# A change to a kernel

A Trainium2 kernel in raw Bass. Each change is traced through the code before it is run; then its result is given, and at the end why.

## The inputs

The reference program's inputs, by name, type and shape:

~~~text
L0_attn_hidden_states: float32 [16, 256, 128]
L0_attn_Wq: float32 [128, 128]
L0_attn_Wk: float32 [128, 128]
L0_attn_Wv: float32 [128, 128]
L0_attn_conv_q: float32 [128, 4]
L0_attn_conv_k: float32 [128, 4]
L0_attn_conv_v: float32 [128, 4]
L0_attn_Wb: float32 [4, 128]
L0_attn_Wmix: float32 [4, 128]
L0_attn_norm_w: float32 [32]
L0_attn_Wo: float32 [128, 128]
L0_ffn_Wq: float32 [128, 128]
L0_ffn_bq: float32 [128]
L0_ffn_Wk: float32 [128, 128]
L0_ffn_bk: float32 [128]
L0_ffn_Wv: float32 [128, 128]
L0_ffn_bv: float32 [128]
L0_ffn_Wo: float32 [128, 128]
L0_ffn_bo: float32 [128]
L0_ffn_gW: float32 [128, 8]
L0_ffn_gb: float32 [8]
L0_ffn_W1: float32 [8, 128, 256]
L0_ffn_b1: float32 [8, 256]
L0_ffn_W2: float32 [8, 256, 128]
L0_ffn_b2: float32 [8, 128]
L0_ffn_ln1_g: float32 [128]
L0_ffn_ln1_b: float32 [128]
L0_ffn_ln2_g: float32 [128]
L0_ffn_ln2_b: float32 [128]
L1_attn_w_in: float32 [128, 512]
L1_attn_conv_w: float32 [256, 1, 4]
L1_attn_conv_b: float32 [256]
L1_attn_w_B: float32 [256, 16]
L1_attn_w_C: float32 [16, 256]
L1_attn_w_out: float32 [256, 128]
L1_ffn_Wg: float32 [8, 128]
L1_ffn_W1: float32 [8, 256, 128]
L1_ffn_W2: float32 [8, 128, 256]
L1_ffn_W3: float32 [8, 256, 128]
L2_attn_w1: float32 [128, 128]
L2_attn_w2: float32 [128, 128]
L2_attn_v: float32 [128, 1]
L2_ffn_centroids: float32 [8, 128]
L2_ffn_ln_g: float32 [128]
L2_ffn_ln_b: float32 [128]
L2_ffn_w1: float32 [8, 128, 512]
L2_ffn_b1: float32 [8, 512]
L2_ffn_w2: float32 [8, 512, 128]
L2_ffn_b2: float32 [8, 128]
L3_attn_pos_embed: float32 [4, 256, 128]
L3_attn_W_Q: float32 [16, 128, 64]
L3_attn_b_Q: float32 [16, 64]
L3_attn_W_K: float32 [16, 128, 64]
L3_attn_b_K: float32 [16, 64]
L3_attn_W_V: float32 [16, 128, 64]
L3_attn_b_V: float32 [16, 64]
L3_attn_W_O: float32 [16, 64, 128]
L3_attn_b_O: float32 [128]
L3_ffn_gate_w: float32 [6, 128]
L3_ffn_gate_b: float32 [6]
L3_ffn_ew1: float32 [6, 128, 128]
L3_ffn_ew2: float32 [6, 128, 128]
L3_ffn_ew3: float32 [6, 128, 128]
L3_ffn_fc1: float32 [128, 128]
L3_ffn_fc2: float32 [128, 128]
L3_ffn_fc3: float32 [128, 128]
~~~

## The kernel

This version passes the check below. Parts that the changes do not touch are left out, as marked.

~~~python
from contextlib import ExitStack, contextmanager
import concourse.bass as bass
import numpy as np
from concourse import mybir
F32 = mybir.dt.float32
BF16 = mybir.dt.bfloat16
I32 = mybir.dt.int32
ALU = mybir.AluOpType
ACT = mybir.ActivationFunctionType
AX = mybir.AxisListType
P = 128
D = 128
BATCH = 16
SEQ = 256
# ... lines 15 to 17 left out
GT = GB * P
# ... lines 19 to 37 left out
        self.engine, self.sem, self.count = engine, sem, 0
# ... lines 39 to 45 left out
    def sb(self, name, shape, dt=F32):
        return self.ctx.enter_context(self.nc.sbuf_tensor(name, shape, dt))
    def psum(self, name, shape, dt=F32):
        return self.ctx.enter_context(self.nc.psum_tensor(name, shape, dt))
def opening(nc, c, m, h, pairs):
    with phase(nc, ["filled", "cut", "zero", "same", "clear", "loaded_sp", "loaded_act"]) as (block, _, sems):
# ... lines 52 to 65 left out
        def _(pool):
# ... lines 67 to 84 left out
            for n in range(CPB):
                part = slice(n * CHUNK, (n + 1) * CHUNK)
# ... lines 87 to 115 left out
ROW = D + 16
# ... lines 117 to 120 left out
        self.xnt = mem.sb("xn_ch", [P, TOK])
# ... lines 122 to 137 left out
        mem = Memory(nc, ctx)
# ... lines 139 to 155 left out
        self.done = self.norm_ready if gain is None else self.gained
# ... lines 157 to 297 left out
        mem = Memory(nc, ctx)
# ... lines 299 to 434 left out
def experts(nc, c, st, name, src_ch, w_tok, n_exp, chunks, func, w1, w2, b1=None, w3=None, b2=None, residual=None, ready=(), spent=(),
# ... lines 436 to 441 left out
    with ExitStack() as ctx:
        mem = Memory(nc, ctx)
# ... lines 444 to 449 left out
        py = [mem.psum(f"{name}_py{k}", [P, GB, D]) for k in range(2)]
# ... lines 451 to 468 left out
        with phase(nc, [name + "_" + n for n in names], GRP // G, spent=list(spent) + (first.sems + second.sems if closing else [])) as (block, i, sems):
# ... lines 470 to 578 left out
            def _(dve):
                def add(x):
# ... lines 581 to 587 left out
                    for j in range(GB):
                        y, now = py[x % 2][:, j, :], acc[:, g, j, :]
# ... lines 590 to 592 left out
                        if e == 0 and biased:
                            now = residual[:, g * GB + j, :]
# ... lines 595 to 684 left out
CHUNK = 32
HEADS = 4
HD = 32
# ... lines 688 to 705 left out
def project(nc, c, st, m, w3, taps, w_gates, fetch, fetched):
# ... lines 707 to 713 left out
    with ExitStack() as ctx:
        mem = Memory(nc, ctx)
# ... lines 716 to 718 left out
        xs = mem.sb("gp_x", [P, 2, GT])
# ... lines 720 to 729 left out
        with nc.allow_non_contiguous_dma(reason="128 biases, one to a partition"), phase(nc, names) as (block, _, sems):
# ... lines 731 to 733 left out
            def turn_of(t, n):
# ... lines 735 to 780 left out
            def _(act):
# ... lines 782 to 785 left out
                def save_triangle(t):
# ... lines 787 to 789 left out
                    for j in range(2):
                        part = slice(j * CHUNK, (j + 1) * CHUNK)
# ... lines 792 to 815 left out
            def _(dve):
# ... lines 817 to 826 left out
                def save_triangle(t):
# ... lines 828 to 830 left out
                    for j in range(2, CPB):
                        part = slice(j * CHUNK, (j + 1) * CHUNK)
# ... lines 833 to 873 left out
def recur(nc, c, st, m, w_o, norm_w, inv, eps, fetch, fetched):
    with ExitStack() as ctx:
        mem = Memory(nc, ctx)
# ... lines 877 to 888 left out
        px = mem.psum("gr_px", [P, SG, P])
        py = mem.psum("gr_py", [P, SG, P])
# ... lines 891 to 897 left out
        with phase(nc, names) as (block, _, sems):
# ... lines 899 to 919 left out
            def _(pe):
                def scores(t, first):
                    for g in range(SG):
                        for h, bank in ((first, px), (first + 1, py)):
                            part = slice(h * HD, (h + 1) * HD)
# ... lines 925 to 932 left out
                def values(t):
                    pe.wait_ge(in_ready, 3 * t + 2)
                    pe.wait_ge(inv_loaded[t % 2], 16 * CPB * (t // 2 + 1))
                    for g in range(SG):
                        for h in range(HEADS):
                            part = slice(h * HD, (h + 1) * HD)
# ... lines 939 to 943 left out
                def keys(t):
                    for g in range(SG):
                        for h in range(HEADS):
                            part = slice(h * HD, (h + 1) * HD)
                            ins = pe.matmul(px[part, g, :], k_in[:, t % 2, g, part], inv[:, t % 2, h, g, :], start=True, stop=True)
                    ins.then_inc(wt_ready, 1)
                def from_state(t):
                    pe.wait_ge(state_saved, CPB * t)
                    pe.wait_ge(wt_saved, t + 1)
                    for g in range(SG):
                        for j in range(CPB):
                            cols = slice(g * P + j * CHUNK, g * P + (j + 1) * CHUNK)
                            ins = pe.matmul(pu[rows(j), g, :], wt[:, cols], state[:, j, g, :], start=False, stop=True,
                                            skip_group_check=True)
                    ins.then_inc(u_ready, 1)
                    pe.wait_ge(o_taken, t)
                    for g in range(SG):
                        for j in range(CPB):
                            pe.matmul(po[rows(j), g, :], by_seq[:, g * CPB + j, t, :], state[:, j, g, :], start=(g == 0), stop=True,
                                      skip_group_check=True)
# ... lines 964 to 970 left out
                def inside(t):
                    pe.wait_ge(u_saved, t + 1)
                    pe.wait_ge(attn_saved, HEADS * (t + 1))
                    for g in range(SG):
                        for h in range(HEADS):
                            part = slice(h * HD, (h + 1) * HD)
# ... lines 977 to 1061 left out
            def _(dve):
# ... lines 1063 to 1076 left out
                def take(t):
                    dve.wait_ge(o_ready, t + 1)
                    now = o[:, t % 2, :, :]
# ... lines 1080 to 1154 left out
        self.wv = mem.sb("l0a_wv", [P, D])
        self.wo = mem.sb("l0a_wo", [P, D])
        self.bq = mem.sb("l0a_bq", [P, quads])
        self.bk = mem.sb("l0a_bk", [P, quads])
        self.bv = mem.sb("l0a_bv", [P, 1])
        self.bo = mem.sb("l0a_bo", [P, D])
# ... lines 1161 to 1172 left out
def layers01(nc, c, st, a, landed, band, gathered, scattered):
    E, F = 8, 256
    U = E * F // P
    with ExitStack() as ctx:
        mem = Memory(nc, ctx)
# ... lines 1178 to 1219 left out
        mem = Memory(nc, ctx)
# ... lines 1221 to 1250 left out
        mem = Memory(nc, ctx)
# ... lines 1252 to 1255 left out
        sent = nc.dram_tensor("l1x_sent", (TOK, D), F32, kind="Internal").ap()
        made = nc.dram_tensor("l1x_made", (TOK, D), F32, kind="Internal").ap()
        layer1(nc, c, st, (w_in, taps, conv_b, w_b, w_c, w_out), next_ready, (w1, w3, w2), ffn, next_ffn_fetched, score, sent, made, band,
               gathered, scattered, landed, [next_fetched, next_ffn_fetched])
def attention16(nc, c, st, m, h, inv, eps, at, fetched, count):
    HEADS, HD, ROW = 16, 8, 32
    QUADS = HEADS // 4
    SCALE = HD ** -0.5
    ALL = BATCH * QUADS
    PAIRS = 2 * ALL
    LAG = 5
    STEPS = 8 * BATCH + 11
    def heads_of(m):
        return (m // 2) // QUADS, (m // 2) % QUADS, (2 * (m % 2), 2 * (m % 2) + 1)
    def jobs(m):
# ... lines 1271 to 1289 left out
    order = [("qk", 0), ("qk", 1)] + [j for m in range(STEPS) for j in jobs(m)]
    x_turn = {j: n for n, j in enumerate(j for j in order if j[0] in ("qk", "turn"))}
    z_turn = {j: n for n, j in enumerate(j for j in order if j[0] not in ("qk", "turn"))}
    with ExitStack() as ctx:
        mem = Memory(nc, ctx)
        wq, wk, wv, wo, bq, bk, bv, bo, v, peak = h.wq, h.wk, h.wv, h.wo, h.bq, h.bk, h.bv, h.bo, h.v, h.peak
# ... lines 1296 to 1305 left out
        px = mem.psum("l0a_px", [P, 2, SEQ])
        pz = mem.psum("l0a_pz", [P, 2, SEQ])
# ... lines 1308 to 1310 left out
        with phase(nc, names, spent=[fetched]) as (block, _, sems):
# ... lines 1312 to 1350 left out
            def _(pe):
                pe.wait_ge(fetched, count)
                def scores(m):
                    here, there = [], []
                    if m < PAIRS:
                        b, s, heads = heads_of(m)
                        pe.wait_ge(px_free, x_turn["qk", m // 2] + 1)
                        if m >= 2:
                            pe.wait_ge(max_ready, m - 1)
# ... lines 1360 to 1362 left out
                    if 0 <= n < PAIRS:
                        b, s, heads = heads_of(n)
                        pe.wait_ge(px_free, x_turn["turn", n // 2] + 1)
                        if n >= 1:
                            pe.wait_ge(exp_ready, n)
                        there = [(t, j, g, k[ROW * g:ROW * g + ROW, b % 2, s, t * P:(t + 1) * P], q[ROW * g:ROW * g + ROW, b % 2, s, :])
                                 for t in range(2) for j, g in enumerate(heads)]
                    for i in range(4):
                        if here:
                            t, j, g, left, right = here[i]
                            ins = pe.matmul(ps[m % 2][:, j, t, :], left, right, start=True, stop=True)
                            if i == 3:
                                ins.then_inc(scores_ready, 1)
# ... lines 1376 to 1380 left out
                def qk(n):
                    if x_turn["qk", n]:
                        pe.wait_ge(px_free, x_turn["qk", n])
# ... lines 1384 to 1386 left out
                    pe.matmul(px[:, 1, :], wk[:, 4 * s:4 * s + 4, :], x, start=True, stop=True).then_inc(px_ready, 1)
                def turn(n):
                    pe.wait_ge(px_free, x_turn["turn", n])
                    pe.wait_ge(max_ready, 2 * n + 2)
# ... lines 1391 to 1394 left out
                def pv(n):
# ... lines 1396 to 1398 left out
                    pe.wait_ge(exp_ready, 2 * n + 2)
# ... lines 1400 to 1421 left out
                def output(b):
                    pe.wait_ge(pz_free, z_turn["out", b])
                    for t in range(2):
                        ins = pe.matmul(pz[:, 0, t * P:(t + 1) * P], zt[:, t * P:(t + 1) * P], wo[:, :], start=True, stop=True)
                    ins.then_inc(pz_ready, 1)
# ... lines 1427 to 1434 left out
            def _(act):
                act.wait_ge(fetched, count)
                def save_q(n):
                    act.wait_ge(px_ready, x_turn["qk", n] + 1)
# ... lines 1439 to 1441 left out
                    act.activation(q[:, (n // QUADS) % 2, s, :], px[:, 0, :], ACT.Identity, bias=bq[:, s:s + 1]).then_inc(q_saved, 1)
                def exp(n):
# ... lines 1444 to 1447 left out
                    act.activation(prob[:, (n // 2) % 2, pair, :, :].rearrange("p g t s -> p g (t s)"),
                                   pst[:, :, :, :].rearrange("p g t s -> p g (t s)"), ACT.Exp, scale=SCALE).then_inc(exp_ready, 1)
                def save_z(n):
                    act.wait_ge(pz_ready, z_turn["pv", n] + 1)
                    act.activation(z[:, n % 2, :], pz[:, 0, :], ACT.Copy).then_inc(pz_free, 1)
# ... lines 1453 to 1456 left out
                def save_flip(b):
                    act.wait_ge(pz_ready, z_turn["flip", b] + 1)
                    act.activation(zt[:, :], pz[:, 0, :], ACT.Identity, bias=bv[:, 0:1]).then_inc(pz_free, 1)
# ... lines 1460 to 1474 left out
            def _(dve):
                dve.wait_ge(fetched, count)
                link = Chain(dve, recip_ready)
                def save_k(n):
                    dve.wait_ge(q_saved, n + 1)
                    if n >= 2 * QUADS:
                        dve.wait_ge(turned_scores_ready, 2 * (n - 2 * QUADS) + 2)
                    s = n % QUADS
                    dve.tensor_scalar(k[:, (n // QUADS) % 2, s, :], px[:, 1, :], bk[:, s:s + 1], None, ALU.add).then_inc(px_free, 1)
                def highest(m):
                    n = m // 2
                    dve.wait_ge(scores_ready, m + 1)
# ... lines 1487 to 1489 left out
                    dve.tensor_reduce(to, ps[m % 2][:, :, :, :], AX.X, ALU.max, negate=True).then_inc(max_ready, 1)
                def add_peak(n):
                    dve.wait_ge(px_ready, x_turn["turn", n] + 1)
                    mine = q[:, (n // QUADS) % 2, n % QUADS, :]
                    dve.tensor_tensor(mine, mine, px[:, 0, :], ALU.add).then_inc(px_free, 1)
# ... lines 1495 to 1502 left out
                def add_out(b):
# ... lines 1504 to 1506 left out
                    dve.tensor_tensor(rows, rows, pz[:, 0, :].rearrange("p (t c) -> p t c", t=2), ALU.add).then_inc(pz_free, 1)
# ... lines 1508 to 1533 left out
def layer1(nc, c, st, w, ready, w_ffn, fetch, fetched, score, sent, made, band, gathered, scattered, landed, spent):
# ... lines 1535 to 1543 left out
    STEPS = (0, 2, 3, 5, 6)
    halves = dict(zip(STEPS, [(m, n) for m in range(EARLY, GRP) for n in range(CH)][1:]))
    with ExitStack() as ctx:
        mem = Memory(nc, ctx)
# ... lines 1548 to 1574 left out
        part = mem.sb("l1c_part", [P, E])
# ... lines 1576 to 1584 left out
        what = mem.sb("l1x_what", [P, 2, BLK, GB, V], BF16)
# ... lines 1586 to 1601 left out
        py = mem.psum("l1x_py", [P, GB, D])
# ... lines 1603 to 1609 left out
        with phase(nc, names, spent=spent) as (block, _, sems):
# ... lines 1611 to 1671 left out
            def _(pe):
                pe.wait_ge(*ready)
                x_at = st.xnt[:, :].rearrange("p (s l) -> p s l", s=BATCH)
                def convolve(g, n, first=0, last=TAPS):
# ... lines 1676 to 1679 left out
                    for lag in range(first, last):
                        ins = pe.matmul(p_x[:, :, lag:], w_x[:, n, TAPS - 1 - lag, :],
                                        x_at[:, g * NSEQ:(g + 1) * NSEQ, 0:SEQ - lag], start=(lag == 0), stop=(lag == TAPS - 1),
                                        skip_group_check=True)
                    if last == TAPS:
                        ins.then_inc(x_ready, 1)
                def project(g, n):
                    if CH * g + n >= 1:
                        pe.wait_ge(z_saved, CH * g + n)
                    if g >= 2 and n == 0:
                        pe.wait_ge(o_saved, g - 1)
                    pe.matmul(p_zo[:, :], w_in[:, CH + n, :], st.xnt[:, g * GT:(g + 1) * GT], start=True, stop=True).then_inc(z_ready, 1)
# ... lines 1692 to 1708 left out
                def mix_out(g):
                    pe.wait_ge(yz_ready, CH * (g + 1))
                    pe.wait_ge(z_saved, CH * min(g + 2, GRP))
# ... lines 1712 to 1829 left out
            def _(act):
                act.wait_ge(*ready)
                def save_z(g, n):
                    act.wait_ge(z_ready, CH * g + n + 1)
                    if g >= 2:
                        act.wait_ge(yz_ready, CH * (g - 2) + n + 1)
                    act.activation(zs[:, g % 2, n, :], p_zo[:, :], ACT.Silu).then_inc(z_saved, 1)
                def activate(g, n):
                    act.wait_ge(x_ready, CH * g + n + 1)
# ... lines 1839 to 1841 left out
                def save_drive(g):
# ... lines 1843 to 1845 left out
                    act.activation(drive[:, g % 2, :], p_yb[0:NSEQ * ROWS, 0:SEQ], ACT.Copy, scale=0.1).then_inc(drive_ready, 1)
                def save_out(g):
                    act.wait_ge(o_ready, g + 1)
                    act.activation(st.s[:, g * GB:(g + 1) * GB, :].rearrange("p j d -> p (j d)"), p_zo[:, :], ACT.Copy).then_inc(o_saved, 1)
                def save_xt(e):
# ... lines 1851 to 1853 left out
                    act.activation(xt[:, e % 2, :], pt[:, :, :].rearrange("p b t -> p (b t)"), ACT.Copy).then_inc(xt_saved, 1)
# ... lines 1855 to 1859 left out
                def weigh(e):
                    act.wait_ge(down_ready, e + 1)
                    if e >= 2:
                        act.wait_ge(scattered, 16 * GB * (e - 1))
                    act.wait_ge(found_ready, e + 1)
                    for j in range(GB):
                        ins = act.activation(y[:, e % 2, j, :], py[:, j, :], ACT.Copy, scale=weight[:, e, j:j + 1])
                    ins.then_inc(y_saved, 1)
                act.wait_ge(shifted, 1)
                act.activation(expo[:, :, :], expo[:, :, :], ACT.Exp).then_inc(exp_ready, 1)
# ... lines 1870 to 1894 left out
            def _(dve):
# ... lines 1896 to 1904 left out
                def gate_out(g, n):
                    dve.wait_ge(y_ready, CH * g + n + 1)
                    dve.wait_ge(z_saved, CH * g + n + 1)
# ... lines 1908 to 1951 left out
                def find_ties():
# ... lines 1953 to 1955 left out
                    dve.tensor_reduce(part[:, :], chosen[:, :, :], AX.X, ALU.add).then_inc(part_ready, 1)
# ... lines 1957 to 1969 left out
                def weigh_chosen():
                    dve.wait_ge(exp_ready, 1)
# ... lines 1972 to 2072 left out
def layer2_mix_and_choose(nc, c, st, band, w1, w2, v, ready, scores, chosen, slot, second, src_tok, sent, made, n_exp, count, spent, early):
    KG = 4
# ... lines 2075 to 2092 left out
    with ExitStack() as ctx:
        mem = Memory(nc, ctx)
# ... lines 2095 to 2122 left out
        part = mem.sb("l2c_part", [P, 1])
# ... lines 2124 to 2126 left out
        before = mem.sb("l2c_before", [P, BLK + 1])
# ... lines 2128 to 2158 left out
        with phase(nc, names, spent=spent) as (block, _, sems):
# ... lines 2160 to 2165 left out
            def _(sp):
# ... lines 2167 to 2172 left out
                def load(b):
                    rows = band[b * SEQ * PITCH:(b + 1) * SEQ * PITCH].rearrange("(n p w) -> p n w", p=P, w=PITCH)
                    if b >= 2 * SET:
                        sp.wait_ge(turn_ready, b - 2 * SET + 1)
# ... lines 2177 to 2195 left out
            def _(pe):
# ... lines 2197 to 2200 left out
                def project_again(b):
                    pe.matmul(pp[b % 2][:, 1, :], w1[:, :], st.xnt[:, b * SEQ:(b + 1) * SEQ], start=True, stop=True).then_inc(proj_ready, 1)
                def measure(b, n):
                    pe.wait_ge(tanh_ready, CHUNKS * b + n + 1)
                    for j in range(KG):
                        ins = pe.matmul(ps[b % 2][WIDE * j:WIDE * (j + 1), 0:SEQ], v_place[:, n, :], th[:, b % 2, n * KG + j, :],
                                        start=(n == 0), stop=(n == CHUNKS - 1), skip_group_check=True)
# ... lines 2208 to 2215 left out
                def turn_rows(b):
# ... lines 2217 to 2226 left out
                    ins.then_inc(turn_ready, 1)
                def weigh(b):
                    pe.wait_ge(turn_saved, b + 1)
                    if b == LATE:
                        pe.wait_ge(pq_saved, 2 * BATCH)
                    if b >= LATE + 2:
                        pe.wait_ge(out_saved, b - 1)
                    elif 1 <= b < LATE:
                        pe.wait_ge(out_saved, b)
                    for t in range(2):
                        for s in range(2):
                            ins = pe.matmul(out_in(b)[:, t * D:(t + 1) * D], turned[:, b % 2, 2 * t + s, :], st.xn[:, 2 * b + s, :],
                                            start=(s == 0), stop=(s == 1))
                    ins.then_inc(out_ready, 1)
# ... lines 2241 to 2246 left out
                def count_over(e, s):
# ... lines 2248 to 2252 left out
                    elif s == ROUNDS:
                        pe.wait_ge(part_ready, (ROUNDS + 1) * (e + 1))
                        pe.matmul(p_count[:, 0:1], c.ones[:, :], part[:, 0:1], start=True, stop=True).then_inc(count_ready, 1)
# ... lines 2256 to 2269 left out
                for m in range(BATCH + LAG + 1):
                    for k in range(BEATS):
# ... lines 2272 to 2285 left out
                        if k == (3 if m >= BATCH else 2) and 0 <= m - LAG - 1 < BATCH:
                            weigh(m - LAG - 1)
# ... lines 2288 to 2292 left out
            def _(act):
                def save(b):
                    act.wait_ge(proj_ready, b + 1)
                    if b >= 2:
                        act.wait_ge(sum_ready, BEATS * (b - 1))
                    act.activation(padded[:, b % 2, BEFORE:BEFORE + SEQ], pp[b % 2][:, 0, :], ACT.Copy).then_inc(pq_saved, 1)
                    act.activation(q[:, b % 2, :], pp[b % 2][:, 1, :], ACT.Copy).then_inc(pq_saved, 1)
                def save_rows(b):
                    act.wait_ge(turn_ready, b + 1)
                    if b >= 2:
                        act.wait_ge(out_ready, b - 1)
                    act.activation(turned[:, b % 2, :, :].rearrange("p n t -> p (n t)"), turned_in(b), ACT.Copy).then_inc(turn_saved, 1)
                def save_out(b):
                    act.wait_ge(out_ready, b + 1)
                    act.activation(st.s[:, 2 * b:2 * b + 2, :].rearrange("p n d -> p (n d)"), out_in(b), ACT.Copy).then_inc(out_saved, 1)
                def scale_rows(b):
                    act.activation(src_tok[:, b, 0:D], st.xn[:, b, :], ACT.Copy, scale=second[:, b // GB, b % GB:b % GB + 1])\
                       .then_inc(rows_scaled, 1)
                def open_weights(g):
                    act.wait_ge(shifted, g + 1)
                    act.activation(weights(g), weights(g), ACT.Exp).then_inc(exp_ready, 1)
                act.wait_ge(zero_set, 1)
                save(0)
                for m in range(BATCH + LAG + 1):
                    if m < BATCH:
                        for n in range(CHUNKS):
                            act.wait_ge(sum_ready, BEATS * m + SUMMED[n])
                            part = th[:, m % 2, n * KG:(n + 1) * KG, :]
                            act.activation(part, part, ACT.Tanh).then_inc(tanh_ready, 1)
                            if n == 0 and m + 1 < BATCH:
                                save(m + 1)
# ... lines 2324 to 2327 left out
                        if 0 <= m - LAG - 1 < BATCH:
                            save_out(m - LAG - 1)
# ... lines 2330 to 2335 left out
                    if m >= BATCH and 0 <= m - LAG - 1 < BATCH:
                        save_out(m - LAG - 1)
            @block.gpsimd
            def _(pool):
# ... lines 2340 to 2356 left out
                for b in range(BLK):
                    pool.indirect_dma_start(sent[:, :], bass.IndirectOffsetOnAxis(slot[:, b:b + 1], 0), src_tok[:, b, :], None)\
# ... lines 2359 to 2361 left out
            def _(dve):
                link = Chain(dve, dve_step)
                def add(b, k):
# ... lines 2365 to 2370 left out
                    windows = bass.AP(one.tensor, one.offset, [one.ap[0], [1, wide], [1, SEQ]])
# ... lines 2372 to 2383 left out
                def share(g):
                    spread = [P, 2 * (FIRSTS[g + 1] - FIRSTS[g]), WINDOW]
                    dve.wait_ge(exp_ready, g + 1)
# ... lines 2387 to 2403 left out
                def count_front(e, s):
# ... lines 2405 to 2411 left out
                    elif s == ROUNDS:
# ... lines 2413 to 2416 left out
                        dve.tensor_reduce(part[:, 0:1], got, AX.X, ALU.add).then_inc(part_ready, 1)
# ... lines 2418 to 2490 left out
def layers23(nc, c, st, a, out, landed, band, returned):
    E, F = 8, 512
    U = E * F // P
    sent = nc.dram_tensor("l2x_sent", (TOK, ROW), F32, kind="Internal").ap()
    made = nc.dram_tensor("l2x_made", (TOK, D), F32, kind="Internal").ap()
    with ExitStack() as ctx:
        mem = Memory(nc, ctx)
# ... lines 2498 to 2505 left out
        with ExitStack() as inner:
# ... lines 2507 to 2520 left out
            ffn = [(w1[:, :, :], a["L2_ffn_w1"]), (w2[:, :, :], a["L2_ffn_w2"]), (b1[:, :], a["L2_ffn_b1"]),
                   (b2[:, :, :], bass.AP(bias.tensor, bias.offset, [[0, P], [D, E], [1, D]]))]
# ... lines 2523 to 2525 left out
        NEXT, HEADS, HD = 6, 16, 64
        PAIRS = HEADS // 2
        mem = Memory(nc, ctx)
# ... lines 2529 to 2533 left out
        next_fetched, next_ffn_fetched = (ctx.enter_context(nc.semaphore("l3_" + n)) for n in ("fetched", "ffn_fetched"))
        with ExitStack() as inner:
            mem = Memory(nc, inner)
            wq = mem.sb("l3_wq", [P, PAIRS, P])
            wk = mem.sb("l3_wk", [P, PAIRS, P])
            wv = mem.sb("l3_wv", [P, HEADS * HD])
            wo = mem.sb("l3_wo", [P, PAIRS, D])
            bq = mem.sb("l3_bq", [P, PAIRS])
            bk = mem.sb("l3_bk", [P, PAIRS])
            bv = mem.sb("l3_bv", [P, PAIRS])
            bo = mem.sb("l3_bo", [P, D])
            next_fetch = [(gw[:, :], a["L3_ffn_gate_w"]), (gb[:, :], a["L3_ffn_gate_b"]),
                          (wq[:, :, :], a["L3_attn_W_Q"]), (wk[:, :, :], a["L3_attn_W_K"]), (wv[:, :], a["L3_attn_W_V"]),
                          (wo[:, :, :], a["L3_attn_W_O"]), (bq[:, :], a["L3_attn_b_Q"]), (bk[:, :], a["L3_attn_b_K"]),
                          (bv[:, :], a["L3_attn_b_V"]), (bo[:, :], a["L3_attn_b_O"])]
            ready = (next_fetched, 16 * len(next_fetch))
            routed_experts(nc, c, st, sent, made, E, F // P, w1, w2, b1, b2, columns, (ffn_fetched, 16 * len(ffn)), [ffn_fetched], returned, arrived, early)
            layer_norm(nc, c, "norm3", st.x, None, st.xnt, combined=st, fetch=next_fetch, fetched=next_fetched,
# ... lines 2552 to 2555 left out
            layer3_attention(nc, c, st, (wq, wk, wv, wo, bq, bk, bv, bo), ready, fetch, next_ffn_fetched, [next_fetched],
                             logits, gb, w_tok, w1)
        experts(nc, c, st, "l3e", st.xnt, w_tok, NEXT + 1, 1, ACT.Silu, next_w1, next_w2, w3=next_w3,
                ready=((next_ffn_fetched, 16 * len(fetch)),), spent=[next_ffn_fetched], out=out)
# ... lines 2560 to 2585 stand in the diff
        prob = mem.sb("l3_prob", [P, 4, 2, 3 * P])
        turned = mem.sb("l3_prob_t", [P, 2, 2, 3 * P])
        neg_max = mem.sb("l3_neg_max", [P, 4, 2, 2])
        total = mem.sb("l3_total", [P, 4, 2, 2])
# ... lines 2590 to 2593 left out
        chance, rank = (spare[:, n * N:(n + 1) * N].rearrange("p (b e) -> p b e", e=E) for n in range(2))
        beats = spare[:, 2 * N:(2 + E) * N].rearrange("p (b e f) -> p b e f", e=E, f=E)
        z = st.g[:, :, :].rearrange("p (n m s) d -> p n m (s d)", n=2, m=PAIRS)
        ps = [mem.psum(f"l3_ps{n}", [P, 2, 512]) for n in range(2)]
# ... lines 2598 to 2659 stand in the diff
                    both = [(ps[m % 2][:, h, :], q[h * HD:(h + 1) * HD, b % 2, n, :], k[h * HD:(h + 1) * HD, b % 2, n, :])
                            for h in range(2)]
                    for out, qh, kh in both:
                        pe.matmul(out[:, 0:P], qh[:, 0:P], kh[:, 0:P], start=True, stop=True)
                    for out, qh, kh in both:
                        ins = pe.matmul(out[:, P:3 * P], qh[:, P:], kh[:, :], start=True, stop=True)
                    ins.then_inc(scores_ready, 1)
                def turn(m):
                    pe.wait_ge(prob_ready, 2 * m + 2)
                    if m >= 1:
                        pe.wait_ge(turned_saved, m)
                    for h in range(2):
                        for j in range(3):
                            ins = pe.transpose(pt[:, h, j * P:(j + 1) * P], prob[:, m % 4, h, j * P:(j + 1) * P], c.ident[:, :])
# ... lines 2674 to 2681 stand in the diff
                    both = [(pz[h * HD:(h + 1) * HD, :], slice((2 * n + h) * HD, (2 * n + h + 1) * HD), turned[:, m % 2, h, :])
                            for h in range(2)]
                    for out, cols, pr in both:
                        pe.matmul(out[:, 0:SEQ], v[:, b % 2, 0, cols], pr[:, 0:SEQ], start=True, stop=False, skip_group_check=True)
                    for out, cols, pr in both:
                        ins = pe.matmul(out[:, P:SEQ], v[:, b % 2, 1, cols], pr[:, SEQ:], start=False, stop=True,
                                        skip_group_check=True)
                    ins.then_inc(z_ready, 1)
                for m in range(SLOTS):
                    now = jobs.get(m, [])
                    if m == 0:
                        job(*now[0])
# ... lines 2694 to 2707 stand in the diff
                act.wait_ge(bias_ready, 1)
# ... lines 2709 to 2723 stand in the diff
                        act.wait_ge(turn_ready, m - 3)
                    for h in range(2):
                        for t, cols in ((0, slice(0, P)), (1, slice(P, 3 * P))):
                            act.activation(prob[:, m % 4, h, cols], ps[m % 2][:, h, cols], ACT.Exp, bias=neg_max[:, m % 4, h, t:t + 1],
                                           accum_out=total[:, m % 4, h, t:t + 1]).then_inc(exp_ready, 1)
                def save_z(g):
# ... lines 2730 to 2751 stand in the diff
                        act.activation(chance[:, :, :], chance[:, :, :], ACT.Exp, scale=-1.0).then_inc(chance_ready, 1)
            @block.vector
# ... lines 2754 to 2771 stand in the diff
                        rest = [P, BLK, E - e - 1]
                        ins = dve.tensor_tensor(beats[:, :, e + 1:, e], chance[:, :, e:e + 1].to_broadcast(rest), chance[:, :, e + 1:], ALU.is_ge)
                    if e:
                        rest = [P, BLK, e]
# ... lines 2776 to 2799 left out
                        step(dve.tensor_scalar(small[:, :], small[:, :], 1e-8, None, ALU.add))
                    if m == 11 + E:
                        step(dve.reciprocal(small[:, :], small[:, :]))
                        dve.tensor_tensor(w_tok[:, :, 0:E], w_tok[:, :, 0:E], small[:, :].unsqueeze(2).to_broadcast([P, BLK, E]), ALU.mult)
# ... lines 2804 to 2810 stand in the diff
                        diag = ps[m % 2][:, :, :].rearrange("p h (j n) -> p h j n", n=P)[:, :, 0:3:2, :]
                        future = c.future[:, :].unsqueeze(1).unsqueeze(1).to_broadcast([P, 2, 2, P])
                        dve.tensor_tensor(diag, diag, future, ALU.add).then_inc(masked, 1)
                        dve.wait_ge(masked, m + 1)
                        dve.tensor_reduce(neg_max[:, m % 4, :, 0:1], ps[m % 2][:, :, 0:P], AX.X, ALU.max, negate=True)\
# ... lines 2816 to 2823 stand in the diff
                        sums = total[:, n % 4, :, :].rearrange("p a b -> p (a b)")
                        dve.reciprocal(sums, sums).then_inc(recip_ready, 1)
                    if 2 <= m < ALL + 2:
                        n = m - 2
                        dve.wait_ge(turn_ready, n + 1)
# ... lines 2829 to 2839 stand in the diff
        later = mem.sb("l2x_rows", [P, (E - EARLY_ROWS) * GB, ROW])
        xt = mem.sb("l2x_xt", [P, 2, GT])
        hidden = mem.sb("l2x_hidden", [P, 2, chunks, GT])
# ... lines 2843 to 2846 left out
        py = [inner.enter_context(nc.psum_tensor(f"l2x_py{n}", [P, GB, D], F32)) for n in range(2)]
# ... lines 2848 to 2851 left out
        with phase(nc, loads + names, spent=spent + early) as (block, _, sems):
            loaded, (turned, xt_saved, h_ready, hidden_ready, y_ready, y_saved) = early + sems[:len(loads)], sems[len(loads):]
            @block.sync
            def _(sp):
                for e in range(EARLY_ROWS, E):
                    part = sent[e * GT:(e + 1) * GT, :].rearrange("(b p) d -> p b d", p=P)
                    sp.dma_start(rows(e), part).then_inc(loaded[e], 16)
                for there in returned:
                    sp.wait_ge(there, 16 * BLK // 2)
                for g in range(GRP):
                    part = made[g * GT:(g + 1) * GT, :].rearrange("(b p) d -> p b d", p=P)
                    sp.dma_start(st.g[:, g * GB:(g + 1) * GB, :], part).then_inc(arrived[g], 16)
            @block.gpsimd
            def _(pool):
                for e in range(E):
                    pool.wait_ge(y_saved, e + 1)
                    for j in range(GB):
                        token = rows(e)[:, j, D:D + 1].bitcast(I32)
                        pool.indirect_dma_start(made[:, :], bass.IndirectOffsetOnAxis(token, 0), y[:, e % 2, j, :], None, compute_op=ALU.add)\
# ... lines 2871 to 2938 left out
SG = BATCH // CPB
def gated_stack(nc, a, out):
    with ExitStack() as ctx:
        mem = Memory(nc, ctx)
        c, st = Constants(mem), State(mem)
# ... lines 2944 to 2964 left out
def layout(i):
# ... lines 2966 to 2990 left out
    for n in ("bq", "bk", "bv"):
        o[f"L0_ffn_{n}"] = i[f"L0_ffn_{n}"].reshape(4, 4, 8).transpose(1, 2, 0)
    o["L0_ffn_Wo"] = i["L0_ffn_Wo"].reshape(4, 4, 8, 128).transpose(1, 2, 0, 3)
    for n in ("bo", "gb", "ln1_g", "ln1_b", "ln2_g", "ln2_b"):
# ... lines 2995 to 3020 left out
def kernel(**inputs):
# ... lines 3022 to 3025 left out
    for name, array in layout({k: np.asarray(v) for k, v in inputs.items()}).items():
# ... lines 3027 to 3033 left out
~~~

## The check

Each version is built for the chip and then run in the instruction-level simulator with its race detector on. The run must end, and the outputs must be finite and agree with the reference within bounds. A version can fail by a data race, a semaphore race, a deadlock, NaN or inf, wrong values, a read of memory that it has not written, or a refusal by the build. The simulator fills memory that was never written with NaN and refuses most reads of bytes that still belong to an earlier tile.

## Change 1, to the kernel above

~~~diff
--- before.py
+++ after.py
@@ -2560,26 +2560,26 @@
 def layer3_attention(nc, c, st, w, ready, fetch, fetched, spent, logits, gate_b, w_tok, spare):
     HEADS, HD = 16, 64
     PAIRS = HEADS // 2
-    HALF = HEADS * HD // 2
+    PART = HEADS * HD // 4
     NB = 16
     ALL = NB * PAIRS
-    PLAN = [("qk", n, n - 2) for n in range(PAIRS)] + [("v", n, n - 2) for n in range(4)] + [("out", 0, PAIRS + 4)]
+    PLAN = [("v", n, n - 2) for n in range(PAIRS)] + [("qk", n, n - 2) for n in range(PAIRS)]
     jobs = {}
     for b in range(NB):
         for what, n, at in PLAN:
             if b == 0:
                 at = n + 1 if what == "v" else max(at, 0)
             jobs.setdefault(b * PAIRS + at, []).append((what, b, n))
-    last = max(jobs) + 1
+    for t in jobs:
+        jobs[t].sort(key=lambda j: (t > 0 and j[0] == "qk", j[0] != "qk"))
     order = [job for t in sorted(jobs) for job in jobs[t]]
     turn_of = {job: n for n, job in enumerate(order)}
-    by_act = [sum(j[0] != "out" for j in order[:n]) for n in range(len(order) + 1)]
-    by_dve = [sum(j[0] != "v" for j in order[:n]) for n in range(len(order) + 1)]
+    by_dve = [sum(j[0] == "qk" for j in order[:n]) for n in range(len(order) + 1)]
+    outs = {b * PAIRS + PAIRS + 3 + (2 * n if b < NB - 1 else n): (b, n) for b in range(NB) for n in range(2)}
     with ExitStack() as ctx:
         mem = Memory(nc, ctx)
         wq, wk, wv, wo, bq, bk, bv, bo = w
         bq8 = mem.sb("l3_bq8", [P, PAIRS])
-        xs = mem.sb("l3_x", [P, 2, SEQ])
         q = mem.sb("l3_q", [P, 2, PAIRS, SEQ])
         k = mem.sb("l3_k", [P, 2, PAIRS, SEQ])
         v = mem.sb("l3_v", [P, 2, 2, HEADS * HD])
@@ -2598,62 +2598,57 @@
         pt = mem.psum("l3_pt", [P, 2, 512])
         pz = mem.psum("l3_pz", [P, 512])
         px = mem.psum("l3_px", [P, 512])
-        names = ["l3_" + n for n in ("bias_ready", "x_ready", "job_ready", "job_saved", "k_saved", "scores_ready", "masked", "max_ready", "exp_ready",
+        names = ["l3_" + n for n in ("bias_ready", "job_ready", "job_saved", "k_saved", "out_ready", "out_saved", "scores_ready", "masked", "max_ready", "exp_ready",
                                      "recip_ready", "prob_ready", "turn_ready", "turned_saved", "z_ready", "z_saved", "logits_ready", "chance_ready",
                                      "choose_step")]
         with phase(nc, names, BATCH // NB, spent=spent) as (block, i, sems):
-            (bias_ready, x_ready, job_ready, job_saved, k_saved, scores_ready, masked, max_ready, exp_ready, recip_ready, prob_ready, turn_ready,
+            (bias_ready, job_ready, job_saved, k_saved, out_ready, out_saved, scores_ready, masked, max_ready, exp_ready, recip_ready, prob_ready, turn_ready,
              turned_saved, z_ready, z_saved, logits_ready, chance_ready, choose_step) = sems
-            SLOTS = max(ALL + 4, last)
+            SLOTS = ALL + 5
+            def inputs(b):
+                return st.xnt[:, b * SEQ:(b + 1) * SEQ]
             @block.sync
             def _(sp):
                 for to, what in fetch:
                     sp.dma_start(to, what).then_inc(fetched, 16)
             @block.gpsimd
             def _(pool):
-                def copy_x(b):
-                    if b >= 2:
-                        pool.wait_ge(job_ready, turn_of["qk", b - 2, PAIRS - 1] + 1)
-                    pool.tensor_copy(xs[:, b % 2, :], st.xnt[:, bass.ds(i * (NB * SEQ) + b * SEQ, SEQ)]).then_inc(x_ready, 1)
-                for b in range(2):
-                    copy_x(b)
                 for m in range(ALL):
                     pool.wait_ge(recip_ready, m + 1)
                     near, far = prob[:, m % 4, :, 0:P], prob[:, m % 4, :, P:]
                     pool.tensor_tensor(near, near, total[:, m % 4, :, 0:1].to_broadcast([P, 2, P]), ALU.mult).then_inc(prob_ready, 1)
                     pool.tensor_tensor(far, far, total[:, m % 4, :, 1:2].to_broadcast([P, 2, 2 * P]), ALU.mult).then_inc(prob_ready, 1)
-                    if m % PAIRS == PAIRS - 1 and m // PAIRS + 2 < NB:
-                        copy_x(m // PAIRS + 2)
             @block.tensor
             def _(pe):
                 pe.wait_ge(*ready)
                 def job(what, b, n):
                     m = turn_of[what, b, n]
-                    if by_act[m]:
-                        pe.wait_ge(job_saved, by_act[m])
+                    if m:
+                        pe.wait_ge(job_saved, m)
                     if by_dve[m]:
                         pe.wait_ge(k_saved, by_dve[m])
-                    if what == "out":
-                        pe.wait_ge(z_saved, PAIRS * (b + 1))
-                        for t in range(2):
-                            for g in range(PAIRS):
-                                ins = pe.matmul(px[:, t * P:(t + 1) * P], z[:, b % 2, g, t * P:(t + 1) * P], wo[:, g, :],
-                                                start=(g == 0), stop=(g == PAIRS - 1))
-                    else:
-                        pe.wait_ge(x_ready, b + 1)
-                        x = xs[:, b % 2, :]
+                    x = inputs(b)
                     if what == "qk":
                         pe.matmul(px[:, 0:SEQ], wq[:, n, :], x, start=True, stop=True)
                         ins = pe.matmul(px[:, SEQ:], wk[:, n, :], x, start=True, stop=True)
                     if what == "v":
-                        t, half = n % 2, n // 2
-                        ins = pe.matmul(px[:, :], x[:, t * P:(t + 1) * P], wv[:, half * HALF:(half + 1) * HALF],
-                                        start=True, stop=True)
+                        t, part = n % 2, n // 2
+                        ins = pe.matmul(px[:, 0:PART], x[:, t * P:(t + 1) * P], wv[:, part * PART:(part + 1) * PART], start=True, stop=True)
                     ins.then_inc(job_ready, 1)
+                def output(m):
+                    b, t = outs[m]
+                    pe.wait_ge(z_saved, min(m - 2, ALL))
+                    done = sum(o < m for o in outs)
+                    if done:
+                        pe.wait_ge(out_saved, done)
+                    for g in range(PAIRS):
+                        ins = pe.matmul(pz[:, SEQ:SEQ + P], z[:, b % 2, g, t * P:(t + 1) * P], wo[:, g, :], start=(g == 0), stop=(g == PAIRS - 1),
+                                        skip_group_check=True)
+                    ins.then_inc(out_ready, 1)
                 def scores(m):
                     b, n = m // PAIRS, m % PAIRS
                     done = turn_of["qk", b, n] + 1
-                    pe.wait_ge(job_saved, by_act[done])
+                    pe.wait_ge(job_saved, done)
                     pe.wait_ge(k_saved, by_dve[done])
                     if m >= 2:
                         pe.wait_ge(exp_ready, 4 * (m - 1))
@@ -2674,8 +2669,11 @@
                     ins.then_inc(turn_ready, 1)
                 def weigh(m):
                     b, n = m // PAIRS, m % PAIRS
-                    if n % 4 == 0:
-                        pe.wait_ge(job_saved, by_act[turn_of["v", b, 2 * (n // 4) + 1] + 1])
+                    if n % 2 == 0:
+                        pe.wait_ge(job_saved, turn_of["v", b, n + 1] + 1)
+                    done = sum(o < m + 3 for o in outs)
+                    if done:
+                        pe.wait_ge(out_saved, done)
                     if m >= 1:
                         pe.wait_ge(z_saved, m)
                     pe.wait_ge(turned_saved, m + 1)
@@ -2694,14 +2692,18 @@
                         now = now[1:]
                     if m < ALL:
                         scores(m)
-                    for j in now[0:1]:
-                        job(*j)
+                    if 0 <= m - 3 < ALL:
+                        weigh(m - 3)
+                    for j in now:
+                        if j[0] == "v":
+                            job(*j)
                     if 0 <= m - 2 < ALL:
                         turn(m - 2)
-                    if 0 <= m - 3 < ALL:
-                        weigh(m - 3)
-                    for j in now[1:]:
-                        job(*j)
+                    if m in outs:
+                        output(m)
+                    for j in now:
+                        if j[0] == "qk":
+                            job(*j)
             @block.scalar
             def _(act):
                 load_table(act, c, ACT.Exp)
@@ -2709,15 +2711,16 @@
                 def save(what, b, n):
                     act.wait_ge(job_ready, turn_of[what, b, n] + 1)
                     if what == "qk":
+                        act.wait_ge(k_saved, by_dve[turn_of[what, b, n] + 1])
                         if b >= 2:
                             act.wait_ge(scores_ready, PAIRS * (b - 2) + n + 1)
                         act.activation(q[:, b % 2, n, :], px[:, 0:SEQ], ACT.Identity, bias=bq8[:, n:n + 1], scale=1 / 8)\
                            .then_inc(job_saved, 1)
                     else:
-                        t, half = n % 2, n // 2
+                        t, part = n % 2, n // 2
                         if b >= 2:
-                            act.wait_ge(z_ready, PAIRS * (b - 1))
-                        act.activation(v[:, b % 2, t, half * HALF:(half + 1) * HALF], px[:, :], ACT.Copy).then_inc(job_saved, 1)
+                            act.wait_ge(z_ready, PAIRS * (b - 2) + 2 * part + 2)
+                        act.activation(v[:, b % 2, t, part * PART:(part + 1) * PART], px[:, 0:PART], ACT.Copy).then_inc(job_saved, 1)
                 def exp(m):
                     act.wait_ge(max_ready, 2 * m + 2)
                     if m >= 4:
@@ -2730,22 +2733,22 @@
                     b, n = g // PAIRS, g % PAIRS
                     act.wait_ge(z_ready, g + 1)
                     if b >= 2 and n == 0:
-                        act.wait_ge(job_ready, turn_of["out", b - 2, 0] + 1)
+                        act.wait_ge(out_ready, 2 * (b - 1))
                     act.activation(z[:, b % 2, n, :], pz[:, 0:SEQ], ACT.Identity, bias=bv[:, n:n + 1]).then_inc(z_saved, 1)
                 for m in range(SLOTS):
                     now = jobs.get(m, [])
                     if m == 0:
                         save(*now[0])
                         now = now[1:]
-                    for j in now[0:1]:
-                        if j[0] != "out":
+                    if 0 <= m - 3 < ALL:
+                        save_z(m - 3)
+                    for j in now:
+                        if j[0] == "v":
                             save(*j)
                     if m < ALL:
                         exp(m)
-                    if 0 <= m - 3 < ALL:
-                        save_z(m - 3)
-                    for j in now[1:]:
-                        if j[0] != "out":
+                    for j in now:
+                        if j[0] == "qk":
                             save(*j)
                     if m == 4:
                         act.wait_ge(logits_ready, 1)
@@ -2754,18 +2757,15 @@
             def _(dve):
                 dve.wait_ge(*ready)
                 dve.tensor_scalar(bq8[:, :], bq[:, :], 1 / 8, None, ALU.mult).then_inc(bias_ready, 1)
-                def save(what, b, n):
-                    if what != "v":
-                        dve.wait_ge(job_ready, turn_of[what, b, n] + 1)
-                    if what == "qk":
-                        if b >= 2:
-                            dve.wait_ge(scores_ready, PAIRS * (b - 2) + n + 1)
-                        dve.wait_ge(job_saved, by_act[turn_of[what, b, n] + 1])
-                        dve.tensor_scalar(k[:, b % 2, n, :], px[:, SEQ:], bk[:, n:n + 1], None, ALU.add).then_inc(k_saved, 1)
-                    if what == "out":
-                        dve.tensor_tensor(st.s[:, bass.ds(i * (2 * NB) + 2 * b, 2), :],
-                                          px[:, 0:2 * P].rearrange("p (a b) -> p a b", a=2),
-                                          bo[:, :].unsqueeze(1).to_broadcast([P, 2, D]), ALU.add).then_inc(k_saved, 1)
+                def save_k(what, b, n):
+                    dve.wait_ge(job_ready, turn_of[what, b, n] + 1)
+                    if b >= 2:
+                        dve.wait_ge(scores_ready, PAIRS * (b - 2) + n + 1)
+                    dve.tensor_scalar(k[:, b % 2, n, :], px[:, SEQ:], bk[:, n:n + 1], None, ALU.add).then_inc(k_saved, 1)
+                def save_out(m):
+                    b, t = outs[m]
+                    dve.wait_ge(out_ready, 2 * b + t + 1)
+                    dve.tensor_tensor(st.s[:, 2 * b + t, :], pz[:, SEQ:SEQ + P], bo[:, :], ALU.add).then_inc(out_saved, 1)
                 step = Chain(dve, choose_step)
                 def compare(e):
                     if e + 1 < E:
@@ -2804,7 +2804,7 @@
                 for m in range(SLOTS):
                     now = jobs.get(m, [])
                     if m == 0:
-                        save(*now[0])
+                        save_k(*now[0])
                         now = now[1:]
                     if m < ALL:
                         dve.wait_ge(scores_ready, m + 1)
@@ -2816,8 +2816,6 @@
                            .then_inc(max_ready, 1)
                         dve.tensor_reduce(neg_max[:, m % 4, :, 1:2], ps[m % 2][:, :, P:3 * P], AX.X, ALU.max, negate=True)\
                            .then_inc(max_ready, 1)
-                    for j in now[0:1]:
-                        save(*j)
                     if 1 <= m <= ALL:
                         n = m - 1
                         dve.wait_ge(exp_ready, 4 * n + 4)
@@ -2829,11 +2827,12 @@
                         if n >= 2:
                             dve.wait_ge(z_ready, n - 1)
                         dve.tensor_copy(turned[:, n % 2, :, :], pt[:, :, 0:3 * P]).then_inc(turned_saved, 1)
-                    for j in now[1:2]:
-                        save(*j)
-                    for j in now[2:]:
-                        save(*j)
                     choose(m)
+                    if m in outs:
+                        save_out(m)
+                    for j in now:
+                        if j[0] == "qk":
+                            save_k(*j)
 def routed_experts(nc, c, st, sent, made, E, chunks, w1, w2, b1, b2_rows, columns, ready, spent, returned, arrived, early):
     with ExitStack() as ctx:
         mem = Memory(nc, ctx)
~~~

### Trace

1. The hunks, in order:
   - The plan: eight 256-column v jobs and eight qk jobs per batch, a new sort, `by_act` dropped, `by_dve` recounted, `outs` added, `xs` removed.
   - Names: `x_ready` out, `out_ready` and `out_saved` in; `SLOTS = ALL + 5`.
   - Pool loses `copy_x`.
   - PE: `job` reads `st.xnt`; `output` writes `pz[:, SEQ:SEQ+P]`; `weigh` gets other waits; the slot order changes.
   - ACT: q is saved after k, v by quarters, slot order changed.
   - DVE: `save_k` and `save_out`; both follow `choose(m)`.

2. Names: the new list holds 19 entries and the tuple unpacks 19 in the same order. `last`, `by_act`, `HALF` and `xs` have no printed use left.

3. Job table. ALL = 128. For b=0, slot 0 holds qk0, qk1, qk2; slot 1 v0, qk3; slot 5 v4, qk7; slot 6 v5 of b=0, v0 and qk0 of b=1; slot 8 v7 of b=0, v2 and qk2 of b=1. For b=15, the last jobs are at 120+5 = 125. The sort key puts v before qk for t > 0, and the sort is stable. PE issues v jobs, then qk jobs; ACT saves in that order; DVE saves the qk ones in that order. So `turn_of` equals real issue order on all three.

4. Does px get overwritten early? Job m waits `job_saved >= m`, and `k_saved >= by_dve[m]`. Every job has exactly one ACT save, so the count is exact. At slot 0, qk2 has m=2: it waits for job_saved 2 and k_saved 2. Closed.

5. Can ACT and DVE read the px bank together? `save_k` no longer waits for ACT, but ACT's qk save has `act.wait_ge(k_saved, by_dve[turn_of[what, b, n] + 1])`, so q is read after k. A v job is read by ACT alone, and the next job waits for that save. The Trainium skill's PSUM page calls even read against read on one bank a collision; here the readers are ordered.

6. Is v complete before its use? Pair n reads columns 128n to 128n+127, in part n//2. `weigh` at even n waits `turn_of["v", b, n + 1] + 1`, and jobs n and n+1 are the two token halves of that part. Pair 0: v1 is in slot 2, weigh in slot 3. Pair 6 of b=0: v7 in slot 8, weigh in slot 9. Odd n inherits the earlier wait on PE. Reuse: for b=2, part 0, ACT waits `z_ready >= 2`, which covers pairs 0 and 1, the last readers of that quarter. For b=15, part 3, it waits 104+8 = 112, pairs up to 111. Closed.

7. The pz bank is now shared by z (columns 0 to 255) and the output (256 to 383). It is one 2 KiB bank.
   - Output after z: `output(m)` waits `z_saved >= min(m - 2, ALL)`, so at slot 11 it waits 9, and save_z(8) has finished reading. At 131 and 132 it waits 128.
   - z after output: weigh(9) at slot 12 counts outs below 12, so waits `out_saved >= 1`. weigh(8) at slot 11 counts none and is issued before output(11).
   - ACT reads z again only after that next weigh, so it cannot meet DVE's read.
   - output(132) counts 31 earlier outs and waits for all of them.

8. Do the bank-wide start flags destroy a sum? Per the Trainium skill's PSUM page, a starting matmul clears the bits of the bank in the quadrants it writes, not the data. The eight output matmuls are consecutive, with none from weigh between; each weigh likewise is whole. The partial group in weigh writes 64 partitions per head, two distinct quadrants each. Sums survive.

9. Are the z inputs right? outs for b=0 are 11 and 13; for b=14, 123 and 125; for b=15, 131 and 132. No keys coincide. At slot 11, z_saved >= 9 includes pairs 0 to 7. Reuse: save_z(16) waits `out_ready >= 2`; save_z(120) waits 28, both outputs of b=13. The DVE wait `2*b + t + 1` runs 1 to 32 in order. The rows `2*b + t` cover 0 to 31, as the old two-row write did.

10. Deadlock over the slots. In slot m, PE scores(m) needs qk saves from slot m-2 or earlier (slot 0 for m=0 and 1) and exp(m-2). weigh(m-3) needs turned_saved m-2, from DVE slot m-1. v jobs need last slot's qk saves, then each other's; ACT saves v right after save_z(m-3), whose weigh is already issued. turn(m-2) needs recip from DVE slot m-1. output needs save_z(m-3). qk jobs need `save_k`, which follows save_out(m) on DVE, whose output(m) is issued ahead. exp(m) precedes ACT's qk save and needs only DVE's reductions. Slot 0: qk0, k save, q save, scores, max, exp, then qk1 and qk2. Slots 6 and 132 show no cycle either.

11. Does `choose(m)` before `save_k` close a cycle? ACT computes `chance` at the end of slot 4, after its qk save there, which needs DVE's slot-4 `save_k`. If choose(4) waited for `chance_ready`, DVE would stop first. The lines that place that wait are left out. Only slot 4 or earlier would be fatal: slot 5 meets a finished slot-4 k save. `logits_ready` raised in choose(4) or earlier also works. Printed stages run to m = 11 + E, consistent with a later wait but not proof.

12. st.xnt. `inputs(b)` slices 256 of the TOK columns, F32 in SBUF, legal as moving and stationary operand. norm3 writes it before this phase opens; Pool read the same bytes at the start of this phase without a wait of its own. Printed lines here never write it. The phase's boundary code is left out; the layer 2 PE stream reads `st.xnt` directly in the same style. The semaphore copy_x needed is therefore not missed.

13. Other buffers: q and k overwrites for b >= 2 keep `scores_ready >= PAIRS*(b-2)+n+1`; turned keeps `z_ready >= n - 1`. Each new semaphore has one incrementing engine, and waits are exact or monotonic. Removing `xs` frees 2 KiB per partition, and the Pool loop's prob work needs nothing from it.

14. Weighing: no race, missing write or count fault is found. The riskiest access is the output sharing the pz bank; `pe.wait_ge(z_saved, min(m - 2, ALL))` and the `out_saved` waits in weigh and output close it. What remains open is where choose waits for `chance_ready`. A pass is forecast.

Verdict before the run: it passes the check (chance of passing: 86 in 100).

### Result

The version passed the check. It also gave the right result on a Trainium2 chip.

## Why change 1 passed

A near version failed with a data race:

~~~text
PsumBankConflict: PSUM bank conflict (core 0): DVE READ(l3_pz) and the earlier PE WRITE(l3_pz) both use PSUM bank 6, partitions 0-31, and nothing orders them: the earlier instruction is PE instruction #10661 and engine DVE is only synchronized with PE instructions through #10653.
Prior Instruction I-23217 :  PE Matmult out=[dt.float32@l3_pz_set+256:[[512, 128], [1, 128]]] in=[dt.float32@l3_wo_set+896:[[1024, 128], [1, 128]], dt.float32@ffn_out_set+3968:[[4096, 128], [1, 128]]] start_tensor_calc=False stop_tensor_calc=True tile_size=(128, 128) tile_position=(0, 0)  update:S[l3_out_ready]++1
[cut]
~~~

From that version to this one:

~~~diff
--- before.py
+++ after.py
@@ -2639,6 +2639,10 @@
                     b, t = outs[m]
                     pe.wait_ge(z_saved, min(m - 2, ALL))
+                    done = sum(o < m for o in outs)
+                    if done:
+                        pe.wait_ge(out_saved, done)
                     for g in range(PAIRS):
-                        ins = pe.matmul(pz[:, SEQ:SEQ + P], z[:, b % 2, g, t * P:(t + 1) * P], wo[:, g, :], start=(g == 0), stop=(g == PAIRS - 1), skip_group_check=True)
+                        ins = pe.matmul(pz[:, SEQ:SEQ + P], z[:, b % 2, g, t * P:(t + 1) * P], wo[:, g, :], start=(g == 0), stop=(g == PAIRS - 1),
+                                        skip_group_check=True)
                     ins.then_inc(out_ready, 1)
                 def scores(m):
~~~

The easiest place to break is the end of the last batch. `outs` puts b=15 at slots 131 and 132, and both outputs use `pz[:, SEQ:SEQ + P]`. Elsewhere a `weigh` stands between two outputs, and its `out_saved` wait holds PE back. At 131 and 132 the guard `0 <= m - 3 < ALL` is false, since 128 is not below 128. Only `done = sum(o < m for o in outs)` with `pe.wait_ge(out_saved, done)` in `output` makes output(132) wait for 31 saves.

The near version lacks exactly that wait. Its message shows the last matmul of a group: `wo` offset 896 is g=7, and offset 3968 = 2048 + 7*256 + 128 is an odd batch with t=1. DVE is synchronized through PE #10653, eight matmuls before #10661, so it had seen the previous output only. The reader is therefore likely `save_out(131)` against output(132).

The deciding rule comes from the message and from the Trainium skill's PSUM page: two engines on one bank and quadrant must be ordered. Here even the columns coincide, so the unread output could also be overwritten (not run on a chip). z sums are separated by `z_saved` and by the wait in `weigh`.

The trace in hindsight. The forecast was right. Step 7 decided it: it takes output(132) and counts 31 earlier outs, the wait missing from the near version. It does not say that no `weigh` separates 131 from 132, which makes that line indispensable.

Step 10 is false in "needs only DVE's reductions": exp(m) for m >= 4 also has `act.wait_ge(turn_ready, m - 3)`. Turn m-4 is issued in slot m-2, so no cycle follows.

Step 11 rested on left-out lines about `chance_ready`, and step 12 on the unseen phase boundary and norm3 code. The pass settles both doubts for this version: no deadlock and no race on `st.xnt`.

To carry over. When a PSUM region is reused and the protecting wait sits in another job issued in between, check the pipeline's drain slots, where that job no longer runs, and find a wait that still orders the reader before the next write.
